# A change to a kernel

A Trainium2 kernel in raw Bass. Each change is traced through the code before it is run; then its result is given, and at the end why.

## The inputs

From the reference program:

~~~python
kernel_name = 'mk_gnn_preln_d2_gnn_r8_1e8d78'
~~~

The reference program's inputs, by name, type and shape:

~~~text
x: float32 [3750, 256]
src: int32 [120000]
dst: int32 [120000]
edge_type_8: int32 [120000]
L0_gnn_conv_weights: float32 [8, 4, 256, 64]
L0_gnn_attn_l: float32 [8, 4, 64]
L0_gnn_attn_r: float32 [8, 4, 64]
L0_gnn_h_bias: float32 [256]
L1_gnn_basis: float32 [4, 256, 256]
L1_gnn_comp: float32 [8, 4]
L1_gnn_loop_w: float32 [256, 256]
L1_gnn_h_bias: float32 [256]
L1_gnn_ln_gamma: float32 [256]
L1_gnn_ln_beta: float32 [256]
~~~

## The kernel

This version passes the check below. Parts that the changes do not touch are left out, as marked.

~~~python
from contextlib import ExitStack
import concourse.bass as bass
import numpy as np
from concourse import mybir
N, E, D, NREL, NH, HD = 3750, 120000, 256, 8, 4, 64
NB = 30
TAIL = N - (NB - 1) * 128
PAIRS = (E + NB * 255) // 256
CH = 2 * PAIRS
G = 32
GROUPS = [(k, min(G, CH - k)) for k in range(0, CH, G)]
KT = -(-CH // 128)
# ... lines 13 to 18 left out
BIG = float(2.0**100)
F32, I32, BF16, FR = mybir.dt.float32, mybir.dt.int32, mybir.dt.bfloat16, mybir.dt.float32r
# ... lines 21 to 25 left out
def program(nc, x, src, dst, et, w0, al, ar, hb0, basis, comp, loopw, hb1, gam, bet, out):
    tab0 = nc.dram_tensor("tab0", [NB * 128 * NREL, ROW0], F32).ap()
    tab1 = nc.dram_tensor("tab1", [NB * 128 * NREL, D], F32).ap()
    w1d = nc.dram_tensor("w1d", [128, 18 * 256], F32).ap()
    sdst = nc.dram_tensor("sdst", [EP, 1], F32).ap()
    skey = nc.dram_tensor("skey", [EP, 1], F32).ap()
    okey = nc.dram_tensor("okey", [E], F32).ap()
# ... lines 33 to 42 stand in the diff
        def sb(name, shape, dt=F32):
            return ctx.enter_context(nc.sbuf_tensor(name, shape, dt))
        def sem(name):
            return ctx.enter_context(nc.semaphore(name))
# ... lines 47 to 59 left out
        OHZ = sb("OHZ", [128, 2 * G * 128])
        OH = OHZ[:, :].rearrange("p (s k d) -> p s k d", s=2, d=128)
        W1 = OHZ[:, 0:4608].rearrange("p (c n) -> p c n", c=2)
        ERB = ACC[:, 6656:6656 + NB * 32]
        DLB = OHZ[:, G * 128:].bitcast(BF16).rearrange("p (s k e) -> p s k e", s=2, e=128)
        ALR = (OHZ[:, 4800:6848], Z[:, z0 + 4096:z0 + 6144])
        DN, SN, TN, KN, JN = (OHZ[0:ER, EC * i:EC * (i + 1)] for i in range(5))
# ... lines 67 to 81 stand in the diff
        wel = sb("wel", [128, 2, 64])
        weh = sb("weh", [128, 2, 64], FR)
# ... lines 84 to 87 left out
        HM = [t[:, a:a + 512].rearrange("p (s f) -> p s f", s=2) for t, a in ((ACC, 5120), (OHZ, 5632))]
# ... lines 89 to 112 left out
        offi = sb("offi", [128, KT], I32)
        bkc = sb("bkc", [128, KT])
        bkt = sb("bkt", [KT, 128])
        b260 = sb("b260", [KT, 32], I32)
        b32 = sb("b32", [KT, 64], I32)
        ERM = sb("ERM", [128, 1024])
# ... lines 119 to 127 stand in the diff
        E2 = sb("E2", [128, G * 4])
        QQ = sb("QQ", [128, 129])
        FW = sb("FW", [128, 128])
        BW = sb("BW", [128, 128])
        MX = sb("MX", [128, 128])
        ZR = sb("ZR", [128, 128])
# ... lines 134 to 136 left out
        MK = sb("MK", [1, 6, 128])
        MA = sb("MA", [128, 6, KT])
        MB = sb("MB", [128, 4, KT])
        MC = sb("MC", [128, 2, KT])
        sf = sb("sf", [1, 128])
        tb = sb("tb", [1, 128])
# ... lines 143 to 156 left out
        PB = [ctx.enter_context(nc.psum_tensor(f"PB{i}", [128, 512], F32)) for i in range(8)]
# ... lines 158 to 160 left out
        def sort_if_needed(e):
# ... lines 162 to 213 left out
            with e.If(e.value_load(flag[0:1, 0:1], min_val=0, max_val=E) > 0):
# ... lines 215 to 217 left out
                link(e.affine_select(out=lower, in_=lower, compare_op=ALU.is_gt, fill=0.0, base=0,
                                     pattern=[[-1, 128]], channel_multiplier=1))
# ... lines 220 to 235 left out
                e.dma_start(eq[:, 0:ER], rtot.rearrange("(o q) -> o q", o=1).to_broadcast([ER, ER])).then_inc(q_0, 16)
# ... lines 237 to 246 left out
        s_zero, s_const, s_ve, s_sd, s_nm = (sem(f"s_{n}") for n in ("zero", "const", "ve", "sd", "nm"))
        s_wm, s_wh, s_wx, s_fm, s_fr = (sem(f"s_{n}") for n in ("wm", "wh", "wx", "fm", "fr"))
        s_h, s_tr, s_hm, s_hi, s_lo = (sem(f"s_{n}") for n in ("h", "tr", "hm", "hi", "lo"))
        s_mm, s_e0, s_ev, s_tl = (sem(f"s_{n}") for n in ("mm", "e0", "ev", "tl"))
        s_key, s_pad, s_minus, s_cn, s_cs, s_flag = (sem(f"s_{n}") for n in ("key", "pad", "minus", "cn", "cs", "flag"))
# ... lines 252 to 257 stand in the diff
        s_sr, s_pair, s_add, s_acc, s_o1, s_ge, s_id, s_ap, s_pl = (
            sem(f"s_{n}") for n in ("sr", "pair", "add", "acc", "o1", "ge", "id", "ap", "pl"))
        o_dve, o_act, o_pool = (sem(f"o_{n}") for n in ("dve", "act", "pool"))
        d_x = [sem(f"d_x{i}") for i in range(4)]
        d_e = [sem(f"d_e{i}") for i in range(4)]
        d_w = [sem(f"d_w{i}") for i in range(2)]
        d_a = [sem(f"d_a{i}") for i in range(2)]
        d_m = [sem(f"d_m{i}") for i in range(5)]
        d_b = [sem(f"d_b{i}") for i in range(2)]
        d_key = [sem(f"d_key{i}") for i in range(5)]
# ... lines 268 to 280 stand in the diff
        NG = len(GROUPS)
        full = (NB - 1) * 128
# ... lines 283 to 290 left out
        def pair_no(g, q):
            return GROUPS[g][0] // 2 + q
        def quarters(g):
# ... lines 294 to 299 stand in the diff
            sums = [sum(16 * max(0, min(8, GROUPS[i][1] - 8 * k)) for i in range(g % 2, stop, 2)) for stop in (NG + g % 2, g + 1)]
            return d_fe[g % 2][k], (sums[0] if layer else 0) + sums[1]
        class Order:
            def __init__(self, own):
                self.own, self.count, self.past = own, {}, []
            def of(self, s=None):
                s = s or self.own
                self.count[s.num] = n = self.count.get(s.num, 0) + 1
                self.past = [(s, n), *self.past[:1]]
                return s, 1
            def last(self, k=1):
                return self.past[k - 1]
# ... lines 312 to 317 left out
        def by_chunk(t):
            return t.rearrange("(t p) -> p t", p=128)
# ... lines 320 to 322 left out
        def _(sp):
# ... lines 324 to 338 left out
            for layer in range(2):
# ... lines 340 to 349 left out
                for b in range(NB):
# ... lines 351 to 369 left out
                    if layer == 0 and b == 22:
                        sp.wait_ge(s_loc, 2)
                        sp.dma_start(dlt.rearrange("(t p) e -> p t e", p=128), TLB[:, :, :]).then_inc(d_dlt, 16)
                        sp.wait_ge(s_loc, 3)
# ... lines 374 to 395 stand in the diff
                                 dlt[k0:k0 + n, :].rearrange("(o k) e -> o (k e)", o=1).to_broadcast([128, n * 128])
# ... lines 397 to 437 stand in the diff
                sp.wait_ge(s_pl, (b + 1) // 2)
                if b < NB - 1:
# ... lines 440 to 444 left out
            sp.dma_start(out[full:N, :], X[0:TAIL, NB - 1, :]).then_inc(d_out, 16)
            sp.wait_ge(d_out, 7 * 16)
# ... lines 447 to 453 stand in the diff
            pool.memset(sp4[:, :], 0.0).then_inc(*o.of())
            pool.memset(cnp[:, :], 0.0).then_inc(*o.of())
            pool.iota(iob[:, :], [[1, 128]], base=0, channel_multiplier=0,
                      allow_small_or_imprecise_dtypes=True).then_inc(*o.of())
            pool.iota(io30[:, :], [[1, NB]], base=0, channel_multiplier=0,
# ... lines 459 to 469 stand in the diff
            for i in range(8):
                a, c, u = i // 4, i // 2 % 2, i % 2
# ... lines 472 to 474 left out
                pool.tensor_tensor(PRD[:, n], W0[:, c, n], ALR[a][:, n], ALU.mult).then_inc(*o.of(s_fm))
# ... lines 476 to 481 left out
            for c in range(2):
                for r in range(NREL):
# ... lines 484 to 486 left out
                    pool.tensor_scalar(w, BAS[:, c, 0, :], cmp_[:, 4 * r:4 * r + 1], None, ALU.mult).then_inc(*o.of())
# ... lines 488 to 503 left out
            def fetch(g, tab, width, done):
                k0, n = GROUPS[g]
# ... lines 506 to 524 left out
            for b in range(1, NB, 2):
                a, r = ACC[:, ROW0 * b:ROW0 * b + D], X[:, b, :]
                pool.wait_ge(s_id, b // 2 + 1)
                pool.tensor_tensor(a, a, rows[:, 2, :], ALU.mult).then_inc(*o.of())
# ... lines 529 to 531 left out
        def _(dv):
            o = Order(o_dve)
            dv.memset(X[:, NB - 1, :], 0.0).then_inc(*o.of(s_zero))
            dv.memset(nxi[:, :], 1 << 20).then_inc(*o.of(s_zero))
# ... lines 536 to 549 stand in the diff
                dv.wait_ge(s_sd, no)
                dv.reciprocal(rs[:, a:b], sd[:, a:b]).then_inc(*o.of())
                dv.wait_ge(*o.last())
                dv.scalar_tensor_tensor(nmr[:, a:b], mv[:, a:b, 0], -1.0, rs[:, a:b], ALU.mult,
                                        ALU.mult).then_inc(*o.of(s_nm))
# ... lines 555 to 563 left out
            def split(raw, rest, tmp):
                dv.wait_ge(*o.last())
                dv.tensor_scalar(tmp.bitcast(I32), raw.bitcast(I32), UPPER, None, ALU.bitwise_and).then_inc(*o.of(s_wm))
# ... lines 567 to 591 left out
            def first_columns(layer, b):
# ... lines 593 to 597 left out
                dv.tensor_copy(ST[:, s, 0:2, 0:D], PB[0][:, :].rearrange("p (r f) -> p r f", r=2)).then_inc(*o.of(s_e0))
            def edge_counts():
# ... lines 600 to 602 left out
                dv.scalar_tensor_tensor(KN, SN.bitcast(I32), 8.0, TN.bitcast(I32), ALU.mult, ALU.add).then_inc(*o.of(s_key))
                dv.wait_ge(*o.last(2))
                dv.tensor_copy(JN, DN.bitcast(I32)).then_inc(*o.of(s_key))
                yield
                dv.wait_ge(*o.last(2))
                dv.memset(SN[0:1, 0:128], 0.0).then_inc(*o.of(s_pad))
# ... lines 609 to 614 stand in the diff
                dv.tensor_copy(i, kid[:, :]).then_inc(*o.of())
                dv.wait_ge(*o.last())
                dv.tensor_scalar(i, i, G - 1, None, ALU.bitwise_and).then_inc(*o.of())
                dv.wait_ge(*o.last())
                dv.tensor_copy(MA[:, 1, :], i).then_inc(*o.of())
                dv.wait_ge(*o.last())
                dv.tensor_scalar(MC[:, 0, :], MA[:, 1, :], 0.0, None, ALU.is_gt).then_inc(*o.of())
                dv.wait_ge(*o.last())
                dv.tensor_scalar(MA[:, 1, :], MA[:, 1, :], G - 1.0, None, ALU.is_lt).then_inc(*o.of())
                dv.wait_ge(*o.last())
                dv.tensor_scalar(MA[:, 2, :], kid[:, :], CH - 1.0, None, ALU.not_equal).then_inc(*o.of())
                dv.wait_ge(*o.last())
                dv.tensor_tensor(MC[:, 1, :], MA[:, 1, :], MA[:, 2, :], ALU.mult).then_inc(*o.of())
# ... lines 628 to 702 left out
                dv.wait_ge(d_off, 16 * 2 * KT)
# ... lines 704 to 707 left out
                dv.tensor_copy(TLB[:, :, :], TL[:, :, :]).then_inc(*o.of(s_loc))
                dv.tensor_copy(TI, TK[:, :, :]).then_inc(*o.of())
                dv.wait_ge(*o.last())
                dv.tensor_scalar(TI, TI, 7, None, ALU.bitwise_and).then_inc(*o.of())
                dv.wait_ge(*o.last())
                dv.tensor_copy(TYB[:, :, :], TI).then_inc(*o.of(s_loc))
                for t in range(KT):
                    dv.wait_ge(s_pt, t + 1)
                    dv.wait_ge(*o.last(2))
                    dv.tensor_copy(DL[:, 128 * t:128 * t + 128], PB[5][:, 256:384]).then_inc(*o.of())
                    dv.wait_ge(*o.last(2))
# ... lines 719 to 736 stand in the diff
                dv.tensor_tensor(dl, df, dl, ALU.is_equal).then_inc(*o.of())
                dv.wait_ge(*o.last())
# ... lines 739 to 745 stand in the diff
                dv.tensor_tensor(gb, gb, MC[:, 1, :], ALU.mult).then_inc(*o.of())
                dv.wait_ge(*o.last())
                dv.tensor_scalar(MA[:, 0:2, :], MA[:, 0:2, :], 1.0, CUT, ALU.subtract, ALU.mult).then_inc(*o.of())
                dv.wait_ge(*o.last())
                dv.tensor_scalar(gr, gr, 1.0, CUT, ALU.subtract, ALU.mult).then_inc(*o.of())
                dv.wait_ge(*o.last())
# ... lines 752 to 757 stand in the diff
                dv.wait_ge(*o.last(2))
                if layer == 0:
                    dv.tensor_copy(ST[:, s, :, D:ROW0], PB[4][:, 0:32].rearrange("p (r h) -> p r h", h=4)).then_inc(*o.of())
                    if b == 0:
                        dv.wait_ge(s_wh, 9)
                    dv.tensor_copy(ERB[:, 32 * b:32 * b + 32], PB[4][:, 32:64]).then_inc(*o.of(s_tl))
                else:
                    a = ACC[:, ROW0 * b:ROW0 * b + D]
                    dv.tensor_tensor(a, PB[4][:, 0:D], H[:, s, :], ALU.add).then_inc(*o.of())
# ... lines 767 to 806 left out
            def load_places(g):
                k0, n = GROUPS[g]
                top = (NB - 1) * ROW0
                two = nc.values_load_multi_w_load_instructions(
                    b260[k0 // 128:k0 // 128 + 1, k0 % 128 // 4:(k0 % 128 + n) // 4], engines=[VE],
                    min_val=0, max_val=top << 16 | top, skip_runtime_bounds_check_because=
                    "each half is the offset of a block whose number is clamped to NB - 1 on the chip")[1]
                for i, v in enumerate(h for t in two for h in (t & 65535, t >> 16)):
                    places[k0 // 2 + i] = nc.s_assert_within(dv.snap(v), 0, top, skip_runtime_bounds_check_because=
                                                             "a half is the offset of one of NB blocks")
            def add(i, width, done):
                a = ACC[:, bass.ds(places[i], width)]
# ... lines 819 to 835 stand in the diff
                if g:
                    dv.wait_ge(s_pair, min(pair_no(g - 1, c // 2 + 4), pair_no(g, 0)))
                dv.wait_ge(*o.last(2))
                dv.tensor_tensor(OH[:, 0, c:c + w, :], DL[:, k0 + c:k0 + c + w].unsqueeze(2).to_broadcast([128, w, 128]),
                                 lanes.unsqueeze(1).to_broadcast([128, w, 128]), ALU.is_equal).then_inc(*o.of(s_oh))
            def scale_rows(g, c):
# ... lines 842 to 846 left out
                dv.tensor_tensor(f, f, weights.unsqueeze(3).to_broadcast([128, w, 4, HD]),
                                 ALU.mult).then_inc(*o.of(s_sr))
            def attend(g):
                k0, n = GROUPS[g]
                R, s = 4 * n, g % 2
# ... lines 852 to 854 left out
                ga, gb, mf, mb, co, gr = (MK[:, i, 0:R] for i in range(6))
# ... lines 856 to 859 left out
                dv.tensor_tensor(EV[:, 0:R].rearrange("p (h k) -> p k h", h=4), FE[:, s, 0:n, D:ROW0],
                                 PB[4][:, 128:128 + R].rearrange("p (k h) -> p k h", h=4), ALU.add).then_inc(*o.of())
                if g:
# ... lines 863 to 869 stand in the diff
                dv.tensor_tensor(g0, first(gr), sp4[:, :], ALU.add).then_inc(*o.of())
                if g:
                    dv.wait_ge(s_cc, g)
# ... lines 873 to 879 stand in the diff
                dv.wait_ge(*o.last(2))
                dv.tensor_tensor_scan(BW[0:R, 127::-1], qb, etr, NEG, ALU.add, ALU.max).then_inc(*o.of())
# ... lines 882 to 884 left out
                dv.tensor_copy(PK[0:R, 0:1], FW[0:R, 127:128]).then_inc(*o.of())
                dv.wait_ge(*o.last())
                dv.tensor_copy(PK[0:R, 1:2], BW[0:R, 0:1]).then_inc(*o.of(s_pk))
# ... lines 888 to 890 left out
                dv.tensor_copy(RV[:, 0:2, 0:R],
                               PB[5][0:1, 0:256].rearrange("p (a r) -> p a r", r=128)[:, :, 0:R]).then_inc(*o.of(s_rv))
# ... lines 893 to 940 left out
                if g:
                    dv.wait_ge(s_ff, g)
                    dv.wait_ge(*o.last())
                    dv.tensor_scalar(F4[:, :], PB[4][:, 400:404], 1.0, None, ALU.add).then_inc(*o.of())
                dv.wait_ge(s_wt, g + 1)
                dv.wait_ge(*o.last())
                dv.tensor_copy(FE[:, s, 0:n, D:ROW0],
                               PB[5][:, 256:256 + R].rearrange("p (h k) -> p k h", h=4)).then_inc(*o.of(s_ef))
            def rescale(g):
                at = places[GROUPS[g][0] // 2]
                a = ACC[:, bass.ds(at, D)].rearrange("p (h d) -> p h d", h=4)
                den = ACC[:, bass.ds(dv.snap(at + D, min_val=D, max_val=(NB - 1) * ROW0 + D), 4)]
                dv.wait_ge(*o.last())
# ... lines 954 to 963 stand in the diff
                k0, n = GROUPS[g]
                q0, before = k0 // 2, 16 if g else 0
                steps = attend(g)
                next(steps)
                next(steps)
                for q in range(4, 5) if before else ():
# ... lines 970 to 982 left out
                for c in range(8, n, 8):
# ... lines 984 to 986 left out
                            add(q0 + q, ROW0, 0)
# ... lines 988 to 996 stand in the diff
            for q in range(GROUPS[NG - 1][1] // 2):
                add(GROUPS[NG - 1][0] // 2 + q, ROW0, 0)
            def finish(b):
# ... lines 1000 to 1006 left out
                dv.tensor_tensor(H0[:, s, :].rearrange("p (h d) -> p h d", h=4), a,
                                 rc4[:, s, :].unsqueeze(2).to_broadcast([128, 4, HD]), ALU.mult).then_inc(*o.of())
# ... lines 1009 to 1038 left out
            def onehot(g):
                k0, n = GROUPS[g]
# ... lines 1041 to 1043 left out
                dv.tensor_tensor(OH[:, g % 2, 0:n, :], DL[:, k0:k0 + n].unsqueeze(2).to_broadcast([128, n, 128]),
                                 lanes.unsqueeze(1).to_broadcast([128, n, 128]), ALU.is_equal).then_inc(*o.of(s_o1))
# ... lines 1046 to 1052 stand in the diff
            for g in range(NG):
                k0, n = GROUPS[g]
                load_places(g)
                if g < NB:
                    dv.wait_ge(s_h, 2 * NB)
                    dv.wait_ge(*o.last(2))
                    dv.tensor_tensor(X[:, g, :], X[:, g, :], shift, ALU.add).then_inc(*o.of())
# ... lines 1060 to 1082 left out
        def _(ac):
# ... lines 1084 to 1118 left out
            for layer in range(2):
# ... lines 1120 to 1151 left out
                def turned(g):
                    d = DLB[:, g % 2, 0:GROUPS[g][1], :].rearrange("p k e -> p (k e)")
                    ac.wait_ge(d_dlb[g % 2], 16 * (g // 2 + 1))
                    ac.activation(d, d, ACT.Abs, bias=kid[:, 0:1], scale=-1.0).then_inc(*o.of())
                    ac.wait_ge(*o.last())
                    ac.activation(d, d, ACT.Relu, bias=ones[:, 0:1], scale=-1.0).then_inc(*o.of(s_tu))
                def stage(g):
                    k0, n = GROUPS[g]
                    at = nc.values_load_multi_w_load_instructions(
                        b32[k0 // 128:k0 // 128 + 1, k0 % 128 // 2:(k0 % 128 + n) // 2], engines=[SE],
                        min_val=0, max_val=(NB - 1) * 32, skip_runtime_bounds_check_because=
                        "the number of the block is clamped to NB - 1 on the chip")[1]
                    if g:
                        ac.wait_ge(s_sc, 2 * g)
# ... lines 1166 to 1180 stand in the diff
                        ac.wait_ge(s_fm1, g - 1)
                    ac.activation(fe, fz, ACT.Exp).then_inc(*o.of(s_fx))
                    ac.wait_ge(s_zr, g + 1)
# ... lines 1184 to 1189 stand in the diff
                ac.activation(a, a, ACT.Gelu).then_inc(*o.of(s_ge))
            for first in range(0, NB, 10):
                root(first, first + 10, FIN + NB + first // 10)
                ac.wait_ge(s_nm, FIN + NB + first // 10)
                for b in range(first + 1, first + 10, 2):
                    a = ACC[:, ROW0 * b:ROW0 * b + D]
                    ac.activation(a, a, ACT.Identity, bias=nmr[:, b:b + 1], scale=rs[:, b:b + 1]).then_inc(*o.of(s_id))
        @block.tensor
        def _(pe):
            def flip(layer, b):
# ... lines 1200 to 1204 left out
                pe.transpose(PB[6 + s][:, 128:256], H[:, s, 128:256], ident[:, :]).then_inc(s_tr, 1)
# ... lines 1206 to 1248 left out
            for b in range(NB):
# ... lines 1250 to 1256 left out
                if b == 16:
                    pe.wait_ge(s_cn, 1)
                    pe.matmul(PB[5][:, 256:288], ones[0:ER, :], cnp[0:ER, 0:32], start=True, stop=True).then_inc(s_cs, 1)
                if b == 17:
                    pe.wait_ge(s_bkc, 1)
                    pe.transpose(PB[5][0:KT, 256:384], bkc[:, :], ident[:, :]).then_inc(s_bt, 1)
                if b >= 22:
                    t = b - 22
                    pe.wait_ge(s_loc, 1)
                    pe.wait_ge(d_off, 16 * 2 * KT)
                    if t:
                        pe.wait_ge(s_kt, t)
                    else:
# ... lines 1270 to 1275 stand in the diff
                    pe.wait_ge(s_tu, g + 1)
                    pe.wait_ge(s_eg, g + 1)
                    if g:
                        pe.wait_ge(s_ty, 2 * g)
# ... lines 1280 to 1292 left out
                last.then_inc(s_sc, 1)
            def select(g):
                n = GROUPS[g][1]
                parts = -(-n // 8)
                pe.wait_ge(s_ty, 2 * g + (2 if n > 4 else 1))
# ... lines 1298 to 1301 left out
                for j in range(min(n, 8)):
                    to = PB[4][:, 128:256].rearrange("p (a k h) -> p a k h", a=4, h=4)[:, 0:parts, j, :]
                    last = pe.matmul(to, ERM[0:32 * parts, 128 * j:128 * j + 128],
                                     pick[0:32 * parts, 0:4 * parts].rearrange("p (a h) -> p a h", h=4), start=True, stop=True)
                last.then_inc(s_es, 1)
            def late(g, a, b):
                for q in range(a, b) if g >= 0 else ():
                    if q % 4 == 0:
# ... lines 1310 to 1315 stand in the diff
            pe.wait_ge(s_acc, 1)
            for g in range(NG):
                k0, n = GROUPS[g]
                R = 4 * n
                if g:
# ... lines 1321 to 1326 stand in the diff
                pe.wait_ge(s_pk, g + 1)
                pe.transpose(PB[5][0:1, 0:R], PK[0:R, 0:1], ident[0:R, 0:R])
                pe.transpose(PB[5][0:1, 128:128 + R], PK[0:R, 1:2], ident[0:R, 0:R]).then_inc(s_row, 1)
                late(g - 1, 5, 8)
                pe.wait_ge(s_cf, g + 1)
# ... lines 1332 to 1337 stand in the diff
                    pe.wait_ge(s_fm1, g)
                    pe.wait_ge(s_oh, batch_no(g, 0) + 1)
                    pe.matmul(PB[4][:, 400:404], OH[0:1, 0, 0, :], fm, start=True, stop=True).then_inc(s_ff, 1)
                late(g - 1, 11, 16)
                if g + 1 < NG:
                    scores(g + 1, 0)
                late(g, 0, min(3, n // 2))
                if g + 1 < NG and GROUPS[g + 1][1] > 4:
                    scores(g + 1, 1)
                if n > 6:
                    late(g, 3, 4)
                if g + 1 < NG:
# ... lines 1350 to 1382 left out
~~~

## The check

Each version is built for the chip and then run in the instruction-level simulator with its race detector on. The run must end, and the outputs must be finite and agree with the reference within bounds. A version can fail by a data race, a semaphore race, a deadlock, NaN or inf, wrong values, a read of memory that it has not written, or a refusal by the build. The simulator fills memory that was never written with NaN and refuses most reads of bytes that still belong to an earlier tile.

## Change 1, to the kernel above

~~~diff
--- before.py
+++ after.py
@@ -33,10 +33,7 @@
     place = nc.dram_tensor("place", [N, 1], F32).ap()
     dlt = nc.dram_tensor("dlt", [KT * 128, 128], BF16).ap()
     typ = nc.dram_tensor("typ", [KT * 128, 128], BF16).ap()
-    qd = nc.dram_tensor("qd", [KT * 128, 127], F32).ap()
-    lastd = nc.dram_tensor("lastd", [1 + KT * 128], F32).ap()
-    contd = nc.dram_tensor("contd", [KT * 128 + 1], F32).ap()
-    maskd = nc.dram_tensor("maskd", [6, KT * 128], F32).ap()
+    maskd = nc.dram_tensor("maskd", [6, KT, 4, 4, G], F32).ap()
     rtot = nc.dram_tensor("rtot", [ER], F32).ap()
     ctx = ExitStack()
     with ctx:
@@ -67,15 +64,19 @@
         TK = OHZ[:, 4800:5824].rearrange("p (t e) -> p t e", e=128)
         TL = OHZ[:, 5824:6848].rearrange("p (t e) -> p t e", e=128)
         H = OHZ[:, 6848:7360].rearrange("p (s f) -> p s f", s=2)
-        HT = OHZ[:, 7360:7872].rearrange("p (s f) -> p s f", s=2)
+        MR = OHZ[0:48, 7360:7872].rearrange("p (g h k) -> p g h k", g=4, h=4)
         ER3 = sb("ER3", [128, 3, NB * 32], BF16)
         idb = sb("idb", [128, 128], BF16)
         DL = sb("DL", [128, KT * 128], BF16)
         KI = sb("KI", [128, KT * 128], I32)
         TD = sb("TD", [128, KT, 128])
-        TY = TD[:, :, :].rearrange("p t e -> p (t e)").bitcast(BF16).rearrange("p (s c) -> p s c", s=2)
+        TYR = TD[0:4, 0:4, :].rearrange("p t e -> p (t e)").bitcast(BF16)
+        TY = TD[:, 4:8, :].rearrange("p t e -> p (t e)").bitcast(BF16)
+        QB = sb("QB", [128, KT, 127], BF16)
         iob = sb("iob", [128, 128])
-        ident = sb("ident", [128, 128])
+        IDX = sb("IDX", [128, 130])
+        before, ident, after = IDX[:, 0:128], IDX[:, 1:129], IDX[:, 2:130]
+        AM = sb("AM", [4, 128], BF16)
         ones = sb("ones", [128, 128])
         rows = sb("rows", [128, 4, D])
         cmp_ = sb("cmp", [128, 32])
@@ -119,9 +120,13 @@
         TLB = ERM[:, 0:512].bitcast(BF16).rearrange("p (t e) -> p t e", e=128)
         TYB = ERM[:, 512:1024].bitcast(BF16).rearrange("p (t e) -> p t e", e=128)
         ERG = sb("ERG", [128, G // 2, 96], BF16)
+        AMF = ERM[0:4, 768:896]
         TI = OHZ[:, 1920:2944].bitcast(I32).rearrange("p (t e) -> p t e", e=128)
-        pid = sb("pid", [128, 2], I32)
-        own = sb("own", [128, 2])
+        pid = sb("pid", [128, 3], I32)
+        own = sb("own", [128, 3])
+        keys, keys4 = ERM[:, 896:1024], ERM[:, 0:16]
+        HK = sb("HK", [128, 128], BF16)
+        HK4 = sb("HK4", [128, 16], BF16)
         key16 = sb("key16", [128, 16])
         pick = sb("pick", [128, 16])
         EV = sb("EV", [128, G * 4])
@@ -252,6 +257,8 @@
         s_off, s_bkc, s_bt, s_blk, s_loc, s_pt, s_kt = (sem(f"s_{n}") for n in ("off", "bkc", "bt", "blk", "loc", "pt", "kt"))
         s_m, s_w1p, s_er = (sem(f"s_{n}") for n in ("m", "w1p", "er"))
         s_tu, s_sc, s_ty, s_es, s_oh, s_pick, s_eg = (sem(f"s_{n}") for n in ("tu", "sc", "ty", "es", "oh", "pick", "eg"))
+        s_q, s_dp, s_nx, s_mt, s_mr, s_tb, s_tc, s_st, s_qq = (
+            sem(f"s_{n}") for n in ("q", "dp", "nx", "mt", "mr", "tb", "tc", "st", "qq"))
         s_e2, s_et, s_pk, s_row, s_rv, s_cf, s_cc = (sem(f"s_{n}") for n in ("e2", "et", "pk", "row", "rv", "cf", "cc"))
         s_z, s_fx, s_mx, s_zr, s_xr, s_wt, s_fm1, s_ff, s_ef = (
             sem(f"s_{n}") for n in ("z", "fx", "mx", "zr", "xr", "wt", "fm1", "ff", "ef"))
@@ -268,13 +275,12 @@
         d_lw = [sem(f"d_lw{i}") for i in range(2)]
         d_w1 = [sem(f"d_w1{i}") for i in range(2)]
         d_off = sem("d_off")
-        d_dlt, d_qd, d_last, d_prev, d_cont, d_next, d_mk = (
-            sem(f"d_{n}") for n in ("dlt", "qd", "last", "prev", "cont", "next", "mk"))
+        d_dlt, d_mk = (sem(f"d_{n}") for n in ("dlt", "mk"))
         d_tab = [sem(f"d_tab{i}") for i in range(2)]
-        d_gm, d_gq = sem("d_gm"), sem("d_gq")
+        d_gm = sem("d_gm")
         d_dlb = [sem(f"d_dlb{i}") for i in range(2)]
         d_typ = sem("d_typ")
-        d_ty = [sem(f"d_ty{i}") for i in range(2)]
+        d_ty = sem("d_ty")
         d_fe = [[sem(f"d_fe{i}{j}") for j in range(4)] for i in range(2)]
         d_wj = [sem(f"d_wj{j}") for j in range(5)]
         d_out = sem("d_out")
@@ -294,6 +300,8 @@
             return -(-GROUPS[g][1] // 8)
         def batch_no(g, c):
             return 4 * g + c // 8
+        def halves(g):
+            return 2 if GROUPS[g][1] > 4 else 1
         def scored(g, half):
             return 2 * g + half + 1
         def landed(layer, g, k):
@@ -374,22 +382,6 @@
                         sp.dma_start(typ.rearrange("(t p) e -> p t e", p=128), TYB[:, :, :]).then_inc(d_typ, 16)
                 if layer == 1:
                     break
-                sp.wait_ge(s_minus, 1)
-                sp.dma_start(lastd[0:1].rearrange("(a b) -> a b", a=1), MK[0:1, 0, 0:1]).then_inc(d_last, 16)
-                sp.wait_ge(s_m, 1)
-                sp.dma_start(by_chunk(lastd[1:1 + KT * 128]), MB[:, 1, :]).then_inc(d_last, 16)
-                sp.wait_ge(s_m, 2)
-                sp.dma_start(qd.rearrange("(t p) e -> p t e", p=128), TK[:, :, 0:127]).then_inc(d_qd, 16)
-                sp.wait_ge(d_last, 32)
-                sp.dma_start(MB[:, 2, :], by_chunk(lastd[0:KT * 128])).then_inc(d_prev, 16)
-                sp.dma_start(contd[KT * 128:].rearrange("(a b) -> a b", a=1), MK[0:1, 0, 0:1]).then_inc(d_cont, 16)
-                sp.wait_ge(s_m, 3)
-                sp.dma_start(by_chunk(contd[0:KT * 128]), MA[:, 4, :]).then_inc(d_cont, 16)
-                sp.wait_ge(d_cont, 32)
-                sp.dma_start(MB[:, 3, :], by_chunk(contd[1:1 + KT * 128])).then_inc(d_next, 16)
-                sp.wait_ge(s_m, 4)
-                for i in range(6):
-                    sp.dma_start(by_chunk(maskd[i]), MA[:, i, :]).then_inc(d_mk, 16)
                 def load_targets(g):
                     k0, n = GROUPS[g]
                     sp.dma_start(DLB[:, g % 2, 0:n, :].rearrange("p k e -> p (k e)"),
@@ -397,41 +389,35 @@
                                  ).then_inc(d_dlb[g % 2], 16)
                 def load_types(g):
                     k0, n = GROUPS[g]
-                    for a in range(-(-n // 8)):
-                        w = min(8, n - 8 * a)
-                        sp.dma_start(TY[32 * a:32 * a + 32, g % 2, 0:128 * w],
-                                     typ[k0 + 8 * a:k0 + 8 * a + w, :].rearrange("(o k) e -> o (k e)", o=1).to_broadcast([32, w * 128])
-                                     ).then_inc(d_ty[g % 2], 16)
+                    a = -(-n // 8)
+                    sp.dma_start(TYR[0:a, 0:128 * n // a],
+                                 typ[k0:k0 + n, :].rearrange("(a k) e -> a (k e)", a=a)).then_inc(d_ty, 16)
                 def load_masks(g):
-                    k0, n = GROUPS[g]
-                    for i in range(6):
-                        sp.dma_start(MK[:, i, 0:4 * n].rearrange("p (h k) -> p h k", h=4),
-                                     maskd[i:i + 1, k0:k0 + n].unsqueeze(1).to_broadcast([1, 4, n])).then_inc(d_gm, 16)
-                def load_steps(g):
-                    k0, n = GROUPS[g]
-                    for h in range(4):
-                        sp.dma_start(QQ[n * h:n * h + n, 1:128], qd[k0:k0 + n, :]).then_inc(d_gq, 16)
+                    n = GROUPS[g][1]
+                    w = 4 if n == G else 1
+                    for h in range(0, 4, w):
+                        sp.dma_start(MK[:, :, n * h:n * h + n * w],
+                                     maskd[:, g // 4, g % 4, h:h + w, 0:n].rearrange("(o i) h k -> o i (h k)", o=1)).then_inc(d_gm, 16)
                 sp.wait_ge(d_dlt, 16)
+                sp.wait_ge(s_mr, 1)
+                sp.dma_start(maskd.rearrange("i t g h k -> (i t) (g h k)"), OHZ[0:48, 7360:7872]).then_inc(d_mk, 16)
                 sp.wait_ge(s_er, 1)
                 load_targets(0)
                 sp.wait_ge(d_typ, 16)
                 load_types(0)
+                sp.wait_ge(d_mk, 16)
+                load_masks(0)
                 load_targets(1)
+                sp.wait_ge(s_tb, 2)
                 load_types(1)
-                sp.wait_ge(d_mk, 96)
-                load_masks(0)
-                sp.wait_ge(d_qd, 16)
-                load_steps(0)
                 for g in range(NG):
                     if g + 1 < NG:
                         sp.wait_ge(s_z, g + 1)
                         load_masks(g + 1)
-                        sp.wait_ge(s_mx, g + 1)
-                        load_steps(g + 1)
                     if g + 2 < NG:
                         sp.wait_ge(s_sc, 2 * g + 2)
                         load_targets(g + 2)
-                        sp.wait_ge(s_ty, 2 * g + 2)
+                        sp.wait_ge(s_tb, 2 * g + 4)
                         load_types(g + 2)
             for b in range(4, NB - 1, 5):
                 sp.wait_ge(s_ap, (b + 2) // 2)
@@ -447,7 +433,10 @@
         @block.gpsimd
         def _(pool):
             o = Order(o_pool)
-            pool.memset(ident[:, :], 0.0).then_inc(*o.of())
+            pool.memset(IDX[:, :], 0.0).then_inc(*o.of())
+            pool.memset(MX[:, :], 0.0).then_inc(*o.of())
+            pool.memset(ZR[:, :], 0.0).then_inc(*o.of())
+            pool.memset(AMF[:, :], 1.0).then_inc(*o.of())
             pool.memset(ones[:, :], 1.0).then_inc(*o.of())
             pool.memset(zer[:, :], 0.0).then_inc(*o.of())
             pool.memset(QQ[:, :], 0.0).then_inc(*o.of())
@@ -459,11 +448,24 @@
                       allow_small_or_imprecise_dtypes=True).then_inc(*o.of())
             pool.iota(key16[:, :], [[32, 4], [1, 4]], base=0, channel_multiplier=0,
                       allow_small_or_imprecise_dtypes=True).then_inc(*o.of())
+            pool.iota(keys, [[0, 4], [1, G]], base=0, channel_multiplier=0,
+                      allow_small_or_imprecise_dtypes=True).then_inc(*o.of())
+            pool.iota(keys4, [[0, 4], [1, 4]], base=0, channel_multiplier=0,
+                      allow_small_or_imprecise_dtypes=True).then_inc(*o.of())
             pool.iota(kid[:, :], [[128, KT]], base=0, channel_multiplier=1,
                       allow_small_or_imprecise_dtypes=True).then_inc(*o.of())
             pool.wait_ge(*o.last())
             pool.affine_select(out=ident[:, :], in_=ident[:, :], compare_op=ALU.not_equal, fill=1.0,
                                base=0, pattern=[[-1, 128]], channel_multiplier=1).then_inc(*o.of(s_const))
+            pool.affine_select(out=MX[:, :], in_=MX[:, :], compare_op=ALU.not_equal, fill=1.0,
+                               base=-127, pattern=[[-1, 128]], channel_multiplier=1).then_inc(*o.of())
+            pool.affine_select(out=ZR[:, :], in_=ZR[:, :], compare_op=ALU.not_equal, fill=1.0,
+                               base=127, pattern=[[-1, 128]], channel_multiplier=1).then_inc(*o.of())
+            pool.affine_select(out=AMF[:, :], in_=AMF[:, :], compare_op=ALU.is_ge, fill=0.0,
+                               base=0, pattern=[[1, 128]], channel_multiplier=-32).then_inc(*o.of())
+            pool.wait_ge(*o.last())
+            pool.affine_select(out=AMF[:, :], in_=AMF[:, :], compare_op=ALU.is_ge, fill=0.0,
+                               base=31, pattern=[[-1, 128]], channel_multiplier=32).then_inc(*o.of(s_const))
             for c in range(2):
                 pool.wait_ge(d_w[c], 16)
                 pool.wait_ge(d_a[c], 16)
@@ -536,14 +538,20 @@
             dv.wait_ge(s_const, 1)
             dv.tensor_copy(idb[:, :], ident[:, :]).then_inc(*o.of())
             dv.tensor_copy(pid[:, 0:1], kid[:, 0:1]).then_inc(*o.of())
+            dv.wait_ge(s_const, 2)
+            dv.tensor_copy(AM[:, :], AMF[:, :]).then_inc(*o.of())
             dv.wait_ge(*o.last())
             dv.tensor_scalar(pid[:, 1:2], pid[:, 0:1], 28, 2, ALU.bitwise_and, ALU.logical_shift_right).then_inc(*o.of())
+            dv.wait_ge(*o.last())
+            dv.tensor_scalar(pid[:, 2:3], pid[:, 0:1], G - 1, None, ALU.bitwise_and).then_inc(*o.of())
             dv.wait_ge(*o.last())
             dv.tensor_scalar(pid[:, 0:1], pid[:, 0:1], 99, None, ALU.bitwise_and).then_inc(*o.of())
             dv.wait_ge(*o.last())
             dv.tensor_copy(own[:, :], pid[:, :]).then_inc(*o.of())
             dv.wait_ge(*o.last())
             dv.tensor_scalar(pick[:, :], key16[:, :], own[:, 0:1], None, ALU.is_equal).then_inc(*o.of(s_pick))
+            dv.tensor_scalar(HK[:, :], keys, own[:, 2:3], None, ALU.is_equal).then_inc(*o.of())
+            dv.tensor_scalar(HK4[:, :], keys4, own[:, 2:3], None, ALU.is_equal).then_inc(*o.of())
             def norm_scale(a, b, no):
                 dv.wait_ge(*o.last())
                 dv.tensor_scalar(ve[:, a:b], mv[:, a:b, 1], 1e-5, None, ALU.add).then_inc(*o.of(s_ve))
@@ -609,6 +617,8 @@
                 dv.wait_ge(*o.last(2))
                 dv.memset(SN[0:1, 128:256], FAR).then_inc(*o.of(s_pad))
                 dv.wait_ge(*o.last(2))
+                dv.memset(MK[0:1, 0:2, 0:KT], 0.0).then_inc(*o.of())
+                dv.wait_ge(*o.last())
                 dv.memset(MK[0:1, 0, 0:1], -1.0).then_inc(*o.of(s_minus))
                 i = MA[:, 0, :].bitcast(I32)
                 dv.wait_ge(*o.last())
@@ -719,18 +729,19 @@
                     dv.tensor_copy(KI[:, 128 * t:128 * t + 128], PB[5][:, 384:512]).then_inc(*o.of(s_kt))
                     yield
             def masks():
-                df, dl, dp, cn = (MB[:, i, :] for i in range(4))
+                df, dl = MB[:, 0, :], MB[:, 1, :]
+                dp, cn = PB[5][:, 256:256 + KT], PB[5][:, 264:264 + KT]
                 ga, gb, mf, mb, co, gr = (MA[:, i, :] for i in range(6))
                 dv.wait_ge(*o.last())
                 dv.tensor_copy(df, TD[:, :, 0]).then_inc(*o.of())
                 dv.wait_ge(*o.last())
                 dv.tensor_copy(dl, TD[:, :, 127]).then_inc(*o.of(s_m))
-                q = TK[:, :, 0:127]
+                q = TL[:, :, 0:127]
                 dv.wait_ge(*o.last())
                 dv.tensor_tensor(q, TD[:, :, 0:127], TD[:, :, 1:128], ALU.subtract).then_inc(*o.of())
                 dv.wait_ge(*o.last())
-                dv.tensor_scalar(q, q, BIG, None, ALU.mult).then_inc(*o.of(s_m))
-                dv.wait_ge(d_prev, 16)
+                dv.tensor_scalar(QB[:, :, :], q, BIG, None, ALU.mult).then_inc(*o.of(s_q))
+                dv.wait_ge(s_dp, 1)
                 dv.wait_ge(*o.last())
                 dv.tensor_tensor(co, df, dp, ALU.is_equal).then_inc(*o.of(s_m))
                 dv.wait_ge(*o.last())
@@ -739,7 +750,7 @@
                 dv.tensor_tensor(gr, co, dl, ALU.mult).then_inc(*o.of())
                 dv.wait_ge(*o.last())
                 dv.tensor_tensor(ga, gr, MC[:, 0, :], ALU.mult).then_inc(*o.of())
-                dv.wait_ge(d_next, 16)
+                dv.wait_ge(s_nx, 1)
                 dv.wait_ge(*o.last())
                 dv.tensor_tensor(gb, dl, cn, ALU.mult).then_inc(*o.of())
                 dv.wait_ge(*o.last())
@@ -752,6 +763,9 @@
                 dv.tensor_scalar(mf, co, 1.0, CUT, ALU.subtract, ALU.mult).then_inc(*o.of())
                 dv.wait_ge(*o.last())
                 dv.tensor_scalar(mb, cn, 1.0, CUT, ALU.subtract, ALU.mult).then_inc(*o.of(s_m))
+                dv.wait_ge(s_mt, 1)
+                dv.tensor_copy(MR, PB[5][0:48, 384:512].rearrange("p (g k) -> p g k", g=4).unsqueeze(2)
+                               .to_broadcast([48, 4, 4, G])).then_inc(*o.of(s_mr))
             def last_columns(layer, b):
                 s, i = b % 2, NB * layer + b
                 dv.wait_ge(s_mm, 5 * i + 5)
@@ -819,17 +833,16 @@
                 dv.wait_ge(s_pair, done + i + 1)
                 dv.wait_ge(*o.last())
                 dv.tensor_tensor(a, a, PB[banks[(done + i) % 3]][:, 0:width], ALU.add).then_inc(*o.of(s_add))
-            def types(g):
+            def types(g, half):
                 n = GROUPS[g][1]
-                rows_, w = 32 * -(-n // 8), 64 * min(n, 8)
-                dv.wait_ge(d_ty[g % 2], sum(16 * -(-GROUPS[i][1] // 8) for i in range(g % 2, g + 1, 2)))
-                if g:
+                rows_, w = 32 * -(-n // 8), min(512, 128 * min(n, 8) - 512 * half)
+                if g and half == 0:
                     dv.wait_ge(s_es, g)
-                for i in range(0, 128 * min(n, 8), 512):
-                    dv.wait_ge(s_sc, scored(g, i // 512))
-                    dv.wait_ge(*o.last(2))
-                    dv.scalar_tensor_tensor(ERM[0:rows_, i:i + min(512, 2 * w - i)], TY[0:rows_, g % 2, i:i + min(512, 2 * w - i)], own[0:rows_, 1:2],
-                                            PB[2 + i // 512][0:rows_, 0:min(512, 2 * w - i)], ALU.is_equal, ALU.mult).then_inc(*o.of(s_ty))
+                dv.wait_ge(s_sc, scored(g, half))
+                dv.wait_ge(s_tc, 2 * g + half + 1)
+                dv.wait_ge(*o.last(2))
+                dv.scalar_tensor_tensor(ERM[0:rows_, 512 * half:512 * half + w], TY[0:rows_, 512 * half:512 * half + w], own[0:rows_, 1:2],
+                                        PB[2 + half][0:rows_, 0:w], ALU.is_equal, ALU.mult).then_inc(*o.of(s_ty))
             def onehot0(g, c):
                 k0, n = GROUPS[g]
                 w = min(8, n - c)
@@ -863,7 +876,7 @@
                     dv.wait_ge(s_et, g)
                 dv.wait_ge(*o.last())
                 dv.scalar_tensor_tensor(E2[:, 0:R], EV[:, 0:R], 0.2, EV[:, 0:R], ALU.mult, ALU.max).then_inc(*o.of(s_e2))
-                dv.wait_ge(d_gm, 96 * (g + 1))
+                dv.wait_ge(d_gm, 16 * g + (16 if n == G else 64))
                 dv.wait_ge(*o.last(2))
                 dv.tensor_tensor(cgv, first(mf), sp4[:, :], ALU.add).then_inc(*o.of())
                 dv.wait_ge(*o.last(2))
@@ -873,7 +886,7 @@
                 dv.wait_ge(*o.last(2))
                 dv.memset(final(CF[:, 1, 0:R]), -CUT).then_inc(*o.of())
                 yield
-                dv.wait_ge(d_gq, 64 * (g + 1))
+                dv.wait_ge(s_qq, g + 1)
                 dv.wait_ge(s_et, g + 1)
                 dv.wait_ge(*o.last())
                 dv.tensor_tensor_scan(FW[0:R, :], qf, et_, NEG, ALU.add, ALU.max).then_inc(*o.of())
@@ -954,10 +967,11 @@
                 dv.tensor_tensor(a, a, F4[:, :].unsqueeze(2).to_broadcast([128, 4, HD]), ALU.mult).then_inc(*o.of())
                 dv.wait_ge(*o.last(2))
                 dv.tensor_tensor(den, den, F4[:, :], ALU.mult).then_inc(*o.of())
-            lanes, shift = PB[0][:, 0:128], PB[0][:, 128:384]
+            lanes, shift = PB[5][:, 384:512], PB[0][:, 128:384]
             dv.wait_ge(*o.last())
             dv.tensor_copy(lanes, iob[:, :]).then_inc(*o.of())
-            types(0)
+            types(0, 0)
+            types(0, 1)
             load_places(0)
             onehot0(0, 0)
             for g in range(NG):
@@ -988,9 +1002,11 @@
                     if c == 16:
                         add(q0 + 3, ROW0, 0)
                 if g + 1 < NG:
-                    types(g + 1)
+                    types(g + 1, 0)
                 for c in range(8, n, 8):
                     onehot0(g, c)
+                    if c == 8 and g + 1 < NG and GROUPS[g + 1][1] > 4:
+                        types(g + 1, 1)
                 if g + 1 < NG:
                     onehot0(g + 1, 0)
                     load_places(g + 1)
@@ -1046,7 +1062,6 @@
             dv.wait_ge(s_mm, 10 * NB)
             dv.wait_ge(s_hi, 2 * NB)
             dv.wait_ge(*o.last())
-            dv.tensor_copy(lanes, iob[:, :]).then_inc(*o.of())
             dv.tensor_copy(shift, rows[:, 3, :]).then_inc(*o.of())
             onehot(0)
             onehot(1)
@@ -1166,15 +1181,32 @@
                     for q in range(n // 2):
                         ac.activation(ERG[:, q, :].rearrange("p (i r) -> p i r", i=3), ER3[:, :, bass.ds(at[q], 32)],
                                       ACT.Copy).then_inc(*o.of(s_eg if q == n // 2 - 1 else None))
+                def copy_types(g, half):
+                    n = GROUPS[g][1]
+                    rows_, w = 32 * -(-n // 8), min(512, 128 * min(n, 8) - 512 * half)
+                    ac.wait_ge(s_tb, 2 * g + half + 1)
+                    if g:
+                        ac.wait_ge(s_ty, 2 * g + half - 1)
+                    ac.activation(TY[0:rows_, 512 * half:512 * half + w], PB[0][0:rows_, 0:w], ACT.Copy).then_inc(*o.of(s_tc))
+                def copy_steps(g):
+                    R = 4 * GROUPS[g][1]
+                    ac.wait_ge(s_st, g + 1)
+                    if g:
+                        ac.wait_ge(s_mx, g)
+                    ac.activation(QQ[0:R, 1:128], PB[4][0:R, 261:388], ACT.Copy).then_inc(*o.of(s_qq))
                 turned(0)
                 ac.wait_ge(s_er, 1)
                 ac.wait_ge(s_blk, 1)
                 stage(0)
+                for i in range(2):
+                    copy_types(0, i)
+                copy_steps(0)
                 for g in range(NG):
                     k0, n = GROUPS[g]
                     R = 4 * n
                     if g + 1 < NG:
                         turned(g + 1)
+                        copy_types(g + 1, 0)
                         stage(g + 1)
                     ac.wait_ge(s_z, g + 1)
                     if g > 1:
@@ -1184,6 +1216,10 @@
                     if g:
                         ac.wait_ge(s_wt, g)
                     ac.activation(EX[0:R, :], ZR[0:R, :], ACT.Exp).then_inc(*o.of(s_xr))
+                    if g + 1 < NG:
+                        if halves(g + 1) == 2:
+                            copy_types(g + 1, 1)
+                        copy_steps(g + 1)
             ac.wait_ge(s_add, 2 * NPAIR)
             for b in range(NB):
                 a = ACC[:, ROW0 * b:ROW0 * b + D]
@@ -1270,6 +1306,20 @@
                         pe.wait_ge(s_blk, 1)
                     pe.transpose(PB[5][:, 256:384], TL[:, t, :], ident[:, :])
                     pe.transpose(PB[5][:, 384:512], TK[:, t, :], ident[:, :]).then_inc(s_pt, 1)
+            def broadcast_types(g, half):
+                n = GROUPS[g][1]
+                a, w = -(-n // 8), min(512, 128 * min(n, 8) - 512 * half)
+                pe.wait_ge(d_ty, 16 * (g + 1))
+                if g or half:
+                    pe.wait_ge(s_tc, 2 * g + half)
+                pe.matmul(PB[0][0:32 * a, 0:w], AM[0:a, 0:32 * a], TYR[0:a, 512 * half:512 * half + w],
+                          start=True, stop=True).then_inc(s_tb, 1)
+            def steps(g):
+                n, a = GROUPS[g][1], 32 * (g % 4)
+                if g:
+                    pe.wait_ge(s_qq, g)
+                pe.matmul(PB[4][0:4 * n, 261:388], (HK if n == G else HK4)[a:a + n, 0:4 * n],
+                          QB[a:a + n, g // 4, :], start=True, stop=True).then_inc(s_st, 1)
             def scores(g, half):
                 k0, n = GROUPS[g]
                 if half == 0:
@@ -1310,6 +1360,23 @@
                         pe.wait_ge(s_sr, batch_no(g, 2 * q) + 1)
                         pe.wait_ge(s_oh, batch_no(g, 2 * q) + 1)
                     weigh(g, q, ROW0, 0)
+            pe.wait_ge(s_minus, 1)
+            pe.wait_ge(s_m, 1)
+            dl, co, no, none = MB[:, 1, :], MA[:, 4, :], MK[0:1, 0, 0:KT], MK[0:1, 1, 0:KT]
+            pe.matmul(PB[5][:, 256:256 + KT], before, dl, start=True, stop=False)
+            pe.matmul(PB[5][:, 257:256 + KT], MX[:, :], dl[:, 0:KT - 1], start=False, stop=False)
+            pe.matmul(PB[5][:, 256:256 + KT], ident[0:1, :], no, start=False, stop=True).then_inc(s_dp, 1)
+            pe.wait_ge(s_m, 2)
+            pe.matmul(PB[5][:, 264:264 + KT], after, co, start=True, stop=False)
+            pe.matmul(PB[5][:, 264:263 + KT], ZR[:, :], co[:, 1:KT], start=False, stop=False)
+            pe.matmul(PB[5][:, 264:264 + KT], ident[0:1, :], none, start=False, stop=True).then_inc(s_nx, 1)
+            pe.wait_ge(s_m, 3)
+            pe.transpose(PB[5][0:48, 384:512], MA[:, :, :].rearrange("p i t -> p (i t)"), ident[:, :]).then_inc(s_mt, 1)
+            pe.wait_ge(s_e0, NB)
+            broadcast_types(0, 0)
+            broadcast_types(0, 1)
+            pe.wait_ge(s_q, 1)
+            steps(0)
             scores(0, 0)
             scores(0, 1)
             select(0)
@@ -1321,6 +1388,9 @@
                     pe.wait_ge(s_ef, g)
                 pe.wait_ge(s_e2, g + 1)
                 pe.transpose(PB[4][0:R, 0:128], E2[:, 0:R], ident[:, :]).then_inc(s_et, 1)
+                if g + 1 < NG:
+                    steps(g + 1)
+                    broadcast_types(g + 1, 0)
                 late(g - 1, 4, 5)
                 if g:
                     pe.wait_ge(s_rv, g)
@@ -1332,6 +1402,8 @@
                 pe.matmul(PB[4][0:R, 256:257], CF[:, 0, 0:R], ones[0:1, 0:1], start=True, stop=True)
                 pe.matmul(PB[4][0:R, 257:258], CF[:, 1, 0:R], ones[0:1, 0:1], start=True, stop=True).then_inc(s_cc, 1)
                 late(g - 1, 8, 11)
+                if g + 1 < NG and halves(g + 1) == 2:
+                    broadcast_types(g + 1, 1)
                 pe.wait_ge(s_xr, g + 1)
                 pe.transpose(PB[5][:, 256:256 + R], EX[0:R, :], ident[0:R, 0:R]).then_inc(s_wt, 1)
                 if g:
~~~

### Trace

1. The diff in order.
   - DRAM: `qd`, `lastd` and `contd` go; `maskd` becomes [6,KT,4,4,G].
   - SBUF: `HT` goes and `MR` takes OHZ[0:48,7360:7872]. `TYR` and `TY` lie in TD. `QB` is new. `IDX` holds `before`, `ident`, `after`. `AM`, `AMF`, `keys`, `keys4`, `HK`, `HK4` are new; `pid` and `own` get three columns.
   - Semaphores: nine s_* added; d_qd, d_last, d_prev, d_cont, d_next and d_gq go; `d_ty` becomes single.
   - SP: mask store, types and masks loads re-gated.
   - Pool: new memsets, iotas and selects.
   - Vector: `masks` reads PB[5] 256:272 and copies 384:512 to MR; `types` is split in halves; `lanes` moves to PB[5][384:512].
   - Scalar: `copy_types` (PB[0]) and `copy_steps` (PB[4] 261:388).
   - PE: shifts, the mask transpose, `broadcast_types`, `steps`.

2. Constants. PAIRS = 127650//256 = 498, CH = 996, KT = 8. GROUPS has 31 groups of 32 and one of 4, so NG = 32. `halves` is 2 for g = 0..30 and 1 for g = 31.

3. Shift matrices. After the select, IDX[p,p+1] = 1. `before[p,m]` is 1 at m = p+1, so out[m] = dl[m-1]. `after[p,m]` is 1 at m = p-1, so out[m] = co[m+1]. MX with base -127 has its one at (127,0): columns 257:264 get dl[127,t]. ZR has its one at (0,127): columns 264:271 get co[0,t+1]. `no` is -1 then zeros, written by the memset of `MK[0:1, 0:2, 0:KT]` and the -1.0 memset before `s_minus`. Does the tail differ? The old end value was -1 and now is 0, but that is chunk 1023, beyond 995. The first matmul of each shift has start=True, as the Trainium skill's PSUM page requires, and it covers every column that later ones add to. The second start clears bits, not the dp data.

4. Are MX, ZR and AMF ready? The last AMF select follows `pool.wait_ge(*o.last())` and raises s_const to 2. Vector waits for 2 before s_m, and PE waits s_m. `AMF` is j >= 32p and j <= 32p+31, so it is right. `keys` in ERM are read by Vector into HK before its later TLB/TYB writes.

5. s_m in the printed lines counts dl 1, co 2, mb 3; PE waits 1, 2, 3. `dl` is overwritten only after `dv.wait_ge(s_dp, 1)`, when PE has read it. PE writes cn at s_m = 2, after co has read dp; mb reads cn before s_m = 3. Each Vector instruction has one PSUM input. Could masks wait inside the table loop for a PE step after it? The old form likewise depended on SP steps after its table loop. The call itself is left out.

6. Mask path. The transpose gives row i*8+t and column 32g+k. MR repeats it over h, and the store matches "(i t) (g h k)". `load_masks`: w = 4 for n = 32 gives 128 columns and one DMA; n = 4 gives four DMAs. The wait is 16g+16, and 16*31+64 for the last; both agree. load_targets(1) writes OHZ 6144:8192, over MR, but follows `sp.wait_ge(d_mk, 16)`. load_targets(0) covers part of TL, and s_mr follows the reads of q. MK's old zeros are read by PE before s_mt, and s_mt precedes s_mr. These close.

7. Types. TYR needs 4 rows of 1024 bf16, which is 4*128 fp32: exact. Its overwrite for g+2 waits s_tb 2g+4, both halves of g+1. For group 31, g = 29 waits 62 = 31*2. The load uses one DMA per group, and PE waits 16(g+1). TD was last read by masks before s_mr. TY half 0 of g+1 is rewritten after s_ty 2g+1, half 1 after 2g+2: each is the matching read. PB[0] is rewritten only after s_tc, and its first use follows `pe.wait_ge(s_e0, NB)`.

8. Steps. HK[a:a+32] maps (h,k) to QB[a+k, g//4]. For g = 31, a = 96 and HK4 picks rows 96..99. bf16 keeps zero exact and keeps the exponent of the huge negatives. QQ is rewritten after s_mx g, the old gate. PB[4] 261:388 avoids 0:256, 256:258 and 400:404.

9. Can the queues lock?
   - Start: PE broadcast(0,0), Scalar copy, PE broadcast(0,1), then steps(0); Scalar does both copies, then copy_steps(0). No circle.
   - g = 0: PE sends E2's transpose, steps(1) with s_qq 1, and broadcast(1,0) with s_tc 2 and d_ty 32. Scalar copies with s_tb 3 and s_ty 1.
   - g = 15: broadcast(16,1) waits s_tc 33, raised early in Scalar's trip 15. Scalar's second copy waits s_tb 34 and s_ty 32, both reachable.
   - g = 30: only half 0 of 31 is sent; the guards agree.
   - Vector types(g+1,1) waits scores(g+1,1), which follows late(g,0,3). The old code waited for the same scores before any `onehot0(g, c)`, so the new wait is no tighter.

10. `lanes` in PB[5]: does PE write that bank during a one-hot? PE writes PB[5] after s_pk and after s_xr. Vector's end of attend waits s_wt, and the next s_pk comes after its printed one-hots. Bytes 384:512 are untouched by the printed later writes, so the dropped second copy holds as far as printed. PE's layer 1 lines are left out.

11. PB[4] as a bank: after `s_et`, PE issues steps(g+1) with only s_qq g+1 as wait, while Vector's scans start on s_et g+1. The operand `et_` is defined in omitted lines, but the gate suggests PB[4] 0:128. Then a PE write and a Vector read share a bank with disjoint bytes. The Trainium skill's PSUM page says such overlap collides on hardware, whatever the columns. copy_steps likewise may read that bank beside a scan. No printed line separates them. There is no byte overlap, so a byte-based race finding would not arise; a bank-based one would.

12. Growth in SBUF is about 2.6 KiB per partition, and the total cannot be formed. Operands are legal: PE writes PSUM, Pool stays in SBUF, no matmul exceeds 512 columns.

13. Weighing. Values, counts, ownership and waits all close. The riskiest new access by bytes is load_targets(1) over MR, closed by `sp.wait_ge(d_mk, 16)`. What remains is the bank sharing in PB[4], which would be a race only if the checker works per bank across unordered engines. The expectation is a pass, with that as the leading alternative.

Verdict before the run: it passes the check (chance of passing: 64 in 100).

### Result

The version failed with a data race.

~~~text
PsumBankConflict: PSUM bank conflict (core 0): PE WRITE(PB4) and the earlier Activation READ(PB4) both use PSUM bank 4, partitions 0-31, and nothing orders them: the earlier instruction is Activation instruction #198 and engine PE is only synchronized with Activation instructions through #197.
Prior Instruction I-24370 : ACT Activation wait:S[s_st]>=1 out=[dt.float32@QQ_set+1:[[129, 128], [1, 127]]] in=[dt.float32@PB4_set+261:[[512, 128], [1, 127]], 0, 1, 0] func=ActivationFunctionType.Copy  update:S[s_qq]++1
Current Instruction I-30352 :  PE Matmult wait:S[s_pick]>=1 out=[dt.float32@PB4_set+128:[[512, 128], [32, 4], [1, 4]]] in=[dt.float32@pick_set:[[16, 128], [1, 16]], dt.float32@ERM_set:[[1024, 128], [1, 128]]] start_tensor_calc=True stop_tensor_calc=True tile_size=(128, 128) tile_position=(0, 0) 
~~~

## Trying a fix

Step 11 found this bank sharing. The message's pair is `copy_steps(0)`, Activation #198, reading PB4 from 261, and `select(0)` on PE writing PB4 from 128; PE knows Activation only through #197. Moving `steps` to PB[0], already exchanged only between PE and Activation here, also removes step 11's pairs.

~~~diff
--- before.py
+++ after.py
@@ -1194,5 +1194,5 @@
                     if g:
                         ac.wait_ge(s_mx, g)
-                    ac.activation(QQ[0:R, 1:128], PB[4][0:R, 261:388], ACT.Copy).then_inc(*o.of(s_qq))
+                    ac.activation(QQ[0:R, 1:128], PB[0][0:R, 0:127], ACT.Copy).then_inc(*o.of(s_qq))
                 turned(0)
                 ac.wait_ge(s_er, 1)
@@ -1311,4 +1311,6 @@
                 a, w = -(-n // 8), min(512, 128 * min(n, 8) - 512 * half)
                 pe.wait_ge(d_ty, 16 * (g + 1))
+                if g and half == 0:
+                    pe.wait_ge(s_qq, g)
                 if g or half:
                     pe.wait_ge(s_tc, 2 * g + half)
@@ -1317,7 +1319,6 @@
             def steps(g):
                 n, a = GROUPS[g][1], 32 * (g % 4)
-                if g:
-                    pe.wait_ge(s_qq, g)
-                pe.matmul(PB[4][0:4 * n, 261:388], (HK if n == G else HK4)[a:a + n, 0:4 * n],
+                pe.wait_ge(s_tc, 2 * g + halves(g))
+                pe.matmul(PB[0][0:4 * n, 0:127], (HK if n == G else HK4)[a:a + n, 0:4 * n],
                           QB[a:a + n, g // 4, :], start=True, stop=True).then_inc(s_st, 1)
             def scores(g, half):
@@ -1390,5 +1391,4 @@
                 pe.transpose(PB[4][0:R, 0:128], E2[:, 0:R], ident[:, :]).then_inc(s_et, 1)
                 if g + 1 < NG:
-                    steps(g + 1)
                     broadcast_types(g + 1, 0)
                 late(g - 1, 4, 5)
@@ -1407,4 +1407,6 @@
                 pe.wait_ge(s_xr, g + 1)
                 pe.transpose(PB[5][:, 256:256 + R], EX[0:R, :], ident[0:R, 0:R]).then_inc(s_wt, 1)
+                if g + 1 < NG:
+                    steps(g + 1)
                 if g:
                     pe.wait_ge(s_fm1, g)
~~~

PB[0] now alternates between PE and Activation: `steps` waits for the last type copy, and the next `broadcast_types` waits for `s_qq`. PE sends `steps(g + 1)` after the EX transpose, matching Activation's order, so no circle appears; group 31 waits for `s_tc` 63. The new risk is a second bank conflict, likely around `lanes` in PB[5] or in left-out layer 1 lines. Chance of passing: 77 in 100.

The patched version passed the check.

The run confirms that the patch cures the fault; it was not run on a chip. No hunk was tested alone. That PB[0] passes only between PE and Activation in this stretch rests partly on left-out lines: `banks`, from which `add` takes its PSUM bank, is not printed. The patch gives up issuing `steps(g + 1)` straight after the `s_et` transpose, beside the scans. For half 0 the retained `pe.wait_ge(s_tc, 2 * g + half)` adds nothing beyond `s_qq`, which Activation raises after those type copies. The second conflict that the forecast feared did not appear.

## Why change 1 failed

By the Trainium skill's PSUM page, two engines sharing a bank and quadrant need ordering, disjoint columns included. Before the change `load_steps` filled `QQ` by DMA, so the steps touched no PSUM bank.

On a chip an actual overlap would raise PSUM_COLLISION and mostly give wrong read data. Timing might avoid it, because Vector's work lies between; nothing guarantees that. Not run.

The trace in hindsight. Step 8 closed PB[4] with "PB[4] 261:388 avoids 0:256, 256:258 and 400:404", a test by bytes where the rule goes by bank and quadrant. Step 11 found unordered sharing of that bank, but took the scans as its partner and never tested `select`. Step 13 then made the finding conditional on a per-bank checker, although step 11 had itself cited the collision on hardware. Its "Values, counts, ownership and waits all close" was false, since no wait held `select(0)` until `copy_steps(0)` had finished.

Step 9 listed the opening order but stopped at deadlock. Following `select(0)` back through `s_ty` to `s_tc` would have shown that those waits cover `copy_types(0, 1)` and not `copy_steps(0)`, which follows it on Scalar.

Step 11's own pair, `steps(g + 1)` against the scans, was not reached by a run, and its operand `et_` is left out. The patched version lacks it, since steps no longer write PB[4]. Step 11's further claim, that `copy_steps` may read the bank beside a scan with no printed line between them, was wrong for the scans of its own group: they follow `dv.wait_ge(s_qq, g + 1)`, which that copy raises. The scans of the group before are held off by `ac.wait_ge(s_mx, g)`, if `s_mx` is raised after them as its use as the gate for rewriting `QQ` implies; the line that raises it is left out.

Step 12's growth, counted by the tensors' raw sizes: 2032 + 256 + 256 + 32 + 8 + 8 = 2592 bytes, about 2.53 KiB.

To carry over. When a change puts a new PSUM operand into spare columns of a bank already in use, take every other engine's access to that bank and quadrant, the first trip included, and find the semaphore chain that orders it against the new access. The chain must cover the completion of the earlier access of the two, not only that of the instruction before it.
